# A change to a kernel

A Trainium2 kernel in raw Bass. Each change is traced through the code before it is run; then its result is given, and at the end why.

## The inputs

The reference program's inputs, by name, type and shape:

~~~text
x: float32 [3125, 128]
src: int32 [53125]
dst: int32 [53125]
edge_attr_128: float32 [53125, 128]
edge_type_32: int32 [53125]
edge_weight1: float32 [53125, 1]
L0_gnn_weight: float32 [8, 128, 128]
L0_gnn_w_comp: float32 [32, 8]
L0_gnn_bias_param: float32 [128]
L1_gnn_eps: float32 [1]
L1_gnn_W1: float32 [128, 256]
L1_gnn_b1: float32 [256]
L1_gnn_gamma: float32 [256]
L1_gnn_beta: float32 [256]
L1_gnn_W2: float32 [256, 128]
L1_gnn_b2: float32 [128]
~~~

## The kernel

This version passes the check below. Parts that the changes do not touch are left out, as marked.

~~~python
from contextlib import ExitStack
import concourse.bass as bass
from concourse import mybir
F32 = mybir.dt.float32
F16 = mybir.dt.float16
BF16 = mybir.dt.bfloat16
I32 = mybir.dt.int32
ALU = mybir.AluOpType
ACT = mybir.ActivationFunctionType
AX_X = mybir.AxisListType.X
AX_XY = mybir.AxisListType.XY
ENGINE = mybir.EngineType
P = 128
WIN = 20
GROUP = 8
UNIT = 2
# ... lines 17 to 23 stand in the diff
LN_EPS = 1e-5
BN_EPS = 1e-5
def gnn_resnorm_kernel(nc, x, src, dst, edge_attr, etype, norm, weight, w_comp, bias0,
                       eps, w1, b1, gamma, beta, w2, b2, out):
    N, F = x.shape
    E = src.shape[0]
    B = weight.shape[0]
    R = w_comp.shape[0]
    H = w1.shape[1]
    assert F == P and H == 2 * P and R == 32
    T = -(-E // P)
    U = T // UNIT
    GU = GROUP // UNIT
    FRESH = E - (T - 1) * P
    TQ = T // 4
    assert T == 4 * TQ and T % (GROUP * RING) == 0 and 0 < FRESH <= P
    GROUPS = T // GROUP
    NP = N + WIN - 1
    WIDE = 125
    WIDES = -(-N // WIDE)
    assert WIDES * WIDE <= NP and 4 * WIDE <= 512
# ... lines 45 to 47 left out
    assert CHUNKS % 2 == 0 and 0 < REST <= P
    PQ = 13
    PIECES = TQ // PQ
    assert TQ % PQ == 0 and PIECES == 8 and GROUP <= PQ and PQ * 4 * B <= 512 and PQ >= GROUP
    HIGHS = -(-N // P)
    KEYS = HIGHS * WIN
    FAR = 4096.0
    PAIRS = GROUPS // PAIR
    BLOCKS = PAIRS // BLOCK
    ROW = F + P // 2
    assert PAIR * GROUP * P <= 2048 and KEYS <= 512 and FAR > KEYS and BLOCKS % 2 == 1
    PU = PAIR * GU
    RU = RING * GU
    assert T == U * UNIT and 4 % UNIT == 0
    assert GROUPS == PAIR * PAIRS and PAIRS == BLOCK * BLOCKS and RING == PAIR * BLOCK and BLOCK * SPREAD <= 512
    assert HIGHS * SPREAD % GROUP == 0
    x_table = nc.dram_tensor("x_table", (N, ROW), F32, kind="Internal").ap()
    relations = nc.dram_tensor("relations", (4, TQ, P), F16, kind="Internal").ap()
    adjacency = nc.dram_tensor("adjacency", (P, PAIRS, HIGHS * SPREAD), F16, kind="Internal").ap()
    x1_table = nc.dram_tensor("x1_table", (N, F), F32, kind="Internal").ap()
    with ExitStack() as ctx:
        def sb(name, shape, dt=F32):
            return ctx.enter_context(nc.sbuf_tensor(name, shape, dt))
        def sem(name):
            return ctx.enter_context(nc.semaphore(name))
        attrs = sb("attrs", [P, 2 * GROUP, F])
        weighted = sb("weighted", [P, 2, GROUP, B, WIN])
        weighted_flat = weighted[:, :, :, :, :].rearrange("p s t b n -> p (s t b n)")
        rows_a = attrs[0:TQ, :, :].rearrange("p (i q) f -> p i q f", q=4)
        rows_b = weighted_flat[0:TQ, :].rearrange("p (i q f) -> p i q f", q=4, f=F)
# ... lines 78 to 82 left out
        rel_t = sb("rel_t", [P, T])
        norm_t = sb("norm_t", [P, T])
        key_t = sb("key_t", [P, T])
        base_row = sb("base_row", [1, GROUPS, 2, GU], I32)
# ... lines 87 to 89 left out
        coef = sb("coef", [P, T, B])
        coef_flat = coef[:, :, :].rearrange("p t b -> p (t b)")
        adj_flat = sb("adj_flat", [P, max(2 * HIGHS * SPREAD, 4 * PQ * P + 2 * T)], F16)
        adj_ring = adj_flat[:, 0:2 * HIGHS * SPREAD].rearrange("p (s n) -> p s n", s=2)
        assert B * WIDE <= B * F
# ... lines 95 to 97 left out
        etype16_rows = coef_flat[0:TQ, 4 * P:6 * P].bitcast(F16).rearrange("p (q e) -> p q e", q=4)
        high_row, unit_row, step_row = (coef_flat[0:1, (8 + 2 * i) * P:(8 + 2 * i) * P + U] for i in range(3))
        assert U <= 2 * P
# ... lines 101 to 107 left out
        ident16 = sb("ident16", [P, P], F16)
        iota_key = sb("iota_key", [P, KEYS], F16)
        iota_win = sb("iota_win", [P, WIN])
# ... lines 111 to 117 left out
        WEIGHTS_END = WEIGHTS + B * F + 2 * H
        assert WEIGHTS_END <= (T - RING * GROUP) * B
        w_base = coef_flat[:, WEIGHTS:WEIGHTS + B * F].rearrange("p (b o) -> p b o", b=B)
        w1_sb = coef_flat[:, WEIGHTS + B * F:WEIGHTS + B * F + H]
        w2_sb = coef_flat[:, WEIGHTS + B * F + H:WEIGHTS_END].rearrange("p (j o) -> p j o", j=2)
# ... lines 123 to 129 left out
        sums_flat = sb("sums_flat", [P, (B + 1) * NP + SPREAD])
        sums = sums_flat[:, 0:(B + 1) * NP].rearrange("p (b n) -> p b n", n=NP)
        key_hot = etype_hot_flat[:, 0:KEYRING * UNIT * KEYS // 2].bitcast(F16).rearrange("p (s t n) -> p s t n", t=UNIT, n=KEYS)
        x1_t = etype_hot_flat[:, 0:N]
        gathered = sb("gathered", [P, RING * GROUP, ROW])
        gathered_flat = gathered[:, :, :].rearrange("p t f -> p (t f)")
        src_slots = sb("src_slots", [P, RING * GROUP], I32)
        hot = sb("hot", [P, 2, GROUP, WIN])
        wide_hot_sb = weighted_flat[:, B * F + 2 * H:B * F + 2 * H + WIDE]
        wide_weighted = weighted_flat[:, 0:B * WIDE] \
            .rearrange("p (b n) -> p b n", n=WIDE)
        node_stage = attrs[:, 0:2 * CT, :].rearrange("p (s t) f -> p s t f", s=2)
        layer_stage = attrs[:, 2 * CT:4 * CT, :].rearrange("p (s t) f -> p s (t f)", s=2)
        out_stage = gathered_flat[:, 0:HIGHS * F].rearrange("p (t f) -> p t f", f=F)
        x_stage = gathered_flat[:, HIGHS * 3 * F // 2:HIGHS * 3 * F // 2 + 2 * CHUNK] \
            .rearrange("p (s t f) -> p s t f", s=2, f=F)
        x1_parts = gathered_flat[:, 0:HIGHS * 3 * F // 2].bitcast(BF16).rearrange("p (h c f) -> p h c f", c=3, f=F)
        left = coef[:, 0:2 * CHUNK // B, :].rearrange("p (s t) b -> p s (t b)", s=2).rearrange("p s (t f) -> p s t f", f=F)
        adj_blocks = [buffer.rearrange("p (g h n) -> p g h n", g=BLOCK, n=SPREAD) for buffer in
                      (adj_flat[:, 0:BLOCK * HIGHS * SPREAD], sums_flat[:, 0:BLOCK * HIGHS * SPREAD // 2].bitcast(F16))]
# ... lines 150 to 158 left out
        ln_part = sb("ln_part", [P, 2, CT, 6])
        ln_mv = sb("ln_mv", [P, 2, CT, 2])
        ln_std = sb("ln_std", [P, 2, CT])
        ln_rstd = sb("ln_rstd", [P, 2, CT])
        ln_shift = sb("ln_shift", [P, 2, CT])
        psum = ctx.enter_context(nc.psum_tensor("psum", [P, 8, 512], F32))
        def unit_psum(u):
# ... lines 166 to 173 stand in the diff
            return adj_ring[:, p % 2, :].rearrange("p (h n) -> p h n", n=SPREAD)
        const_ready = sem("const_ready")
        src_in = sem("src_in")
        rows_in = sem("rows_in")
        norm_in = sem("norm_in")
        comp_zeroed = sem("comp_zeroed")
        comp_in = sem("comp_in")
# ... lines 181 to 192 left out
        etype_rows_in = sem("etype_rows_in")
        etype16_ready = sem("etype16_ready")
        relations_out = sem("relations_out")
        etype_in = [sem(f"etype_in{i}") for i in range(4)]
        hot_built = sem("hot_built")
        coef_mm = sem("coef_mm")
        coef_ready = sem("coef_ready")
# ... lines 200 to 206 stand in the diff
        added = sem("added")
        keys_ready = sem("keys_ready")
        adj_zeroed = sem("adj_zeroed")
        counts_copied = sem("counts_copied")
        counts_added = sem("counts_added")
        adj_out = [sem(f"adj_out{i}") for i in range(2)]
        table_ready = sem("table_ready")
# ... lines 214 to 257 left out
        def wait_alone(engine, semaphore, value):
            engine.wait_ge(semaphore, value)
            engine.sem_inc(passed, 1)
        def read_flag(engine, which):
            engine.wait_ge(flag_ready, 1)
            return nc.values_load(wide_flag[0:1, 0:1], engines=(which,), min_val=0, max_val=1,
                                  skip_runtime_bounds_check_because="a comparison's result")
        def chunk_pipeline(engine, *stages, order=None):
            def step(k, s):
                for lag in order or range(len(stages)):
                    stage = stages[lag]
                    if stage is None or isinstance(k, int) and not 0 <= k - lag <= CHUNKS:
                        continue
                    rest = isinstance(k, int) and k - lag == CHUNKS
# ... lines 272 to 276 left out
            with engine.Fori(whole // 2, CHUNKS // 2) as i:
# ... lines 278 to 281 left out
        def late(k):
            return isinstance(k, int) and k >= CHUNKS - 2
        def tiles_of(n):
            return [(i, min(P, n - i * P)) for i in range(-(-n // P))]
        def span(k, n):
            return bass.ds(k * CHUNK, n)
# ... lines 288 to 290 left out
        def _(sp):
            for s in range(2):
                sp.sem_inc(x1_out[s], 16)
# ... lines 294 to 304 left out
            sp.dma_start(x_table[0:full, F:ROW].rearrange("(h p) f -> p h f", p=P),
                         ident16[:, :].bitcast(F32).unsqueeze(1).to_broadcast([P, HIGHS - 1, P // 2])
                         ).then_inc(table_ready, 16)
            sp.dma_start(x_table[full:N, F:ROW], ident16[0:N - full, :].bitcast(F32)).then_inc(table_ready, 16)
# ... lines 309 to 313 left out
            with sp.Fori(0, PIECES // 4) as i:
                for s in range(4):
                    wait_alone(sp, hot_built, i * 4 + s + 1)
                    for q in range(4):
                        sp.dma_start(etype_bc[32 * q:32 * q + 32, s, :],
                                     relations[q, bass.ds((i * 4 + s) * PQ, PQ), :].rearrange("t e -> (t e)")
                                     .partition_broadcast(32)).then_inc(etype_in[s], 16)
            wide = read_flag(sp, ENGINE.SP)
            with sp.If(wide < 1):
                def load_attrs(g):
                    if g >= 2:
                        sp.wait_ge(sums_mm, (g - 1) * GU)
                    lo = g % 2 * GROUP
                    last = g + 1 == GROUPS
                    sp.dma_start(attrs[:, lo:lo + GROUP - 1, :],
                                 attr_tiles[:, g * GROUP:g * GROUP + GROUP - 1, :]).then_inc(attrs_in[g % 2], 16)
                    sp.dma_start(attrs[:, lo + GROUP - 1, :],
# ... lines 331 to 337 stand in the diff
                load_attrs(1)
                for g in range(GROUPS):
                    if g + 2 < GROUPS:
                        load_attrs(g + 2)
                    if g % PAIR == PAIR - 1:
                        store_adjacency(g // PAIR)
                for s in range(2):
                    sp.wait_ge(adj_out[s], 16 * (GROUPS // RING))
                def load_block(b, s):
                    wait_alone(sp, nbr_mm, b + 1)
                    sp.dma_start(adj_blocks[s].rearrange("p g h n -> p (g h n)"),
                                 adjacency[:, bass.ds(b * BLOCK, BLOCK), :].rearrange("p g n -> p (g n)")
                                 ).then_inc(adj_in[s], 16)
                load_block(0, 0)
            with sp.Else():
                def load_attr(t, rows):
                    wait_alone(sp, wide_tile[0], t + 1)
                    sp.dma_start(attrs[:, 0, :], rows).then_inc(wide_attr, 16)
                with sp.Fori(0, T - 1) as t:
                    load_attr(t, edge_attr[bass.ds(t * P, P), :])
                load_attr(T - 1, edge_attr[last_edges, :])
            sp.wait_ge(round_done[0], 1)
            def rows_of(table, k, n):
                if n == CHUNK:
                    return table[bass.ds(k * CHUNK, CHUNK), :].rearrange("(t p) f -> p t f", p=P)
# ... lines 363 to 373 left out
            with sp.Fori(0, CHUNKS // 2 - 1) as i:
# ... lines 375 to 386 left out
            with sp.If(wide < 1):
                with sp.Fori(1, BLOCKS // 2) as i:
# ... lines 389 to 391 left out
            def store_out(k, s, n):
                wait_alone(sp, out_ready, (k + 2) * CT + len(tiles_of(n)))
                sp.dma_start(rows_of(out, k, n), out_stage[:, bass.ds(k * CT, CT), :] if n == CHUNK
# ... lines 395 to 398 left out
        def _(pool):
# ... lines 400 to 405 left out
            nc.gpsimd.iota(iota_win[:, :], [[1, WIN]], base=0, channel_multiplier=0, **IMPRECISE).then_inc(const_ready, 1)
# ... lines 407 to 409 left out
            for q in range(4):
                pool.wait_ge(const_ready, 6 + q)
                nc.gpsimd.iota(relation_col[32 * q:32 * q + 32, :], [[1, 1]], base=0, channel_multiplier=1,
                               **IMPRECISE).then_inc(const_ready, 1)
            pool.wait_ge(const_ready, 10)
            nc.gpsimd.iota(iota_key[:, :], [[1, KEYS]], base=0, channel_multiplier=0, **IMPRECISE).then_inc(const_ready, 1)
            nc.gpsimd.memset(zero_col[:, :], 0.0).then_inc(const_ready, 1)
# ... lines 417 to 423 stand in the diff
                        bass.IndirectOffsetOnAxis(src_i[:, t:t + 1], 0)).then_inc(gather_in[u % RU], 16)
            pool.wait_ge(src_i_ready, 1)
            pool.wait_ge(table_ready, 48)
            for u in range(RU):
                gather_unit(u)
            wide = read_flag(pool, ENGINE.Pool)
            with pool.If(wide < 1):
                for u in range(RU, U):
                    gather_unit(u)
            with pool.Else():
                for s in range(RU):
                    pool.wait_ge(gather_in[s], 16 * UNIT)
                for r, table in enumerate((x_table, x1_table)):
# ... lines 437 to 440 left out
                    with pool.Fori(0, T) as t:
                        wait_alone(pool, wide_slot[r], t + 1)
                        pool.indirect_dma_start(
                            gathered[:, 0, 0:table.shape[1]], None, table[:, :],
                            bass.IndirectOffsetOnAxis(src_slots[:, 0:1], 0)).then_inc(wide_gather[r], 16)
        @block.scalar
        def _(act):
            act.sem_inc(agg_relu, 2)
            act.sem_inc(out_ready, 2 * CT)
            act.sem_inc(x1_t_ready, 2)
            act.sem_inc(hidden_ready, 4)
            act.dma_start(x_table[:, 0:F], x[:, :]).then_inc(table_ready, 16)
# ... lines 453 to 456 left out
            nc.scalar.activation(ident16[:, :], ident[:, :], ACT.Copy).then_inc(ident_ready, 1)
            act.wait_ge(const_ready, 13)
            nc.scalar.activation(sums_flat[:, :], zero_col[:, 0:1].to_broadcast([P, (B + 1) * NP + SPREAD]),
                                 ACT.Copy).then_inc(zeroed, 1)
# ... lines 461 to 466 left out
            act.dma_start(eps_col[:, :], eps.partition_broadcast(P)).then_inc(weights_in, 16)
            wide = read_flag(act, ENGINE.Activation)
            def load_weights():
                act.dma_start(w_base, weight.rearrange("b i o -> i b o")).then_inc(weights_in, 16)
                act.dma_start(w1_sb, w1[:, :]).then_inc(weights_in, 16)
                act.dma_start(w2_sb, w2.rearrange("(j p) o -> p j o", p=P)).then_inc(weights_in, 16)
            def zero_adjacency(s, j):
# ... lines 474 to 512 stand in the diff
                        act.wait_ge(gather_in[s], 16 * UNIT)
                    with act.Fori(0, T) as t:
                        act.wait_ge(wide_tile[r], t + 1)
                        nc.scalar.activation(src_slots[:, 0:1], src_i[:, bass.ds(t, 1)], ACT.Copy).then_inc(wide_slot[r], 1)
            wide_slots(0)
            with act.If(wide > 0):
                act.wait_ge(round_done[0], 1)
                load_weights()
            def relu_agg(k, s, n):
                act.wait_ge(agg_mm, k + 1)
                act.wait_ge(agg_turned, k + 1)
                nc.scalar.activation(layer_stage[:, s, 0:n], psum[:, s, 0:n], ACT.Relu,
# ... lines 525 to 532 left out
            def keep_x1(k, s, n):
                act.wait_ge(x1_turned, k + 3)
                nc.scalar.activation(x1_t[:, span(k, n)], psum[:, 4 + s, 0:n], ACT.Copy).then_inc(x1_t_ready, 1)
# ... lines 536 to 540 left out
            def keep_hidden(k, s, n):
                act.wait_ge(hidden_mm, k + 1)
                for j in range(2):
                    nc.scalar.activation(hidden[:, j, span(k, n)], psum[:, 2 * s + j, 0:n], ACT.Identity,
# ... lines 545 to 554 left out
            def normalise_out(k, s, n):
                act.wait_ge(shift_ready, k + 1)
                for i, rows in tiles_of(n):
                    nc.scalar.activation(out_stage[0:rows, bass.ds(k * CT + i, 1), :].rearrange("p t f -> p (t f)"),
                                         psum[0:rows, 2 + s, i * P:(i + 1) * P], ACT.Identity,
                                         bias=ln_shift[0:rows, s, i:i + 1],
                                         scale=ln_rstd[0:rows, s, i:i + 1]).then_inc(out_ready, 1)
            chunk_pipeline(act, relu_hidden, None, deviations(1), normalise_out, order=(0, 3, 2))
# ... lines 563 to 568 stand in the diff
            pe.sem_inc(out_mm, 2)
            pe.sem_inc(out_turned, 2)
            def turn(rows, bank):
                turned_rows = psum[:, bank, 0:T].rearrange("p (t q) -> p q t", q=4)
                for q in range(4):
                    last = nc.tensor.transpose(turned_rows[:, q, :], rows[:, q, :], ident[0:TQ, 0:TQ])
                return last
# ... lines 576 to 579 left out
            for bank, col in ((4, base_col), (5, high_col)):
                unit_rows = psum[0:1, bank, 0:U].rearrange("p (t h) -> p h t", h=2)
                for h in range(2):
                    last = nc.tensor.matmul(unit_rows[:, h, :], col[:, h:h + 1],
                                            ident[0:TQ, 0:TQ], start=True, stop=True)
            last.then_inc(cols_turned, 1)
# ... lines 586 to 589 left out
            def coefficient_products(m, s):
                pe.wait_ge(hot_built, m + 5)
                pe.wait_ge(coef_ready, m + 1)
                for j in range(PQ):
                    for part in range(3):
                        last = nc.tensor.matmul(psum[:, 6 + s % 2, j * 4 * B:(j + 1) * 4 * B],
                                                etype_hot[:, s, j * P:(j + 1) * P], comp_parts[:, part, :],
                                                start=(part == 0), stop=(part == 2))
                last.then_inc(coef_mm, 1)
            pe.wait_ge(norm_in, 16 * 3)
            turn(norm_rows, 0).then_inc(norm_turned, 1)
            pe.wait_ge(comp_split, 1)
            with pe.Fori(0, PIECES // 4) as i:
                for s in range(4):
                    coefficient_products(i * 4 + s, s)
# ... lines 605 to 641 stand in the diff
                    pe.wait_ge(x1_t_ready, k + 1)
                    for i, rows in tiles_of(REST if k == CHUNKS else CHUNK):
                        for c in range(3):
                            last = nc.tensor.matmul(psum[:, 4 + k % 2, i * P:i * P + rows],
                                                    x1_parts[0:rows, k * CT + i, c, :], ident16[0:rows, 0:rows],
                                                    start=(c == 0), stop=(c == 2))
                    last.then_inc(x1_turned, 1)
            def neighbours():
                def block_sums(i, b, s, first=False):
                    pe.wait_ge(adj_in[s], i * 16 + 16)
                    pe.wait_ge(nbr_added, b * BLOCK + BLOCK + 1)
# ... lines 653 to 655 left out
                    for h in range(HIGHS):
                        if first and h >= (CHUNKS - 2) * CT and h % CT == 0:
                            pe.wait_ge(parts_ready, h // CT + 1)
                        for c in range(3):
                            last = nc.tensor.matmul(psum[:, s, 0:BLOCK * SPREAD], x1_parts[:, h, c, :],
                                                    adj_blocks[s][:, :, h, :], start=(h + c == 0),
                                                    stop=(h == HIGHS - 1 and c == 2))
                    last.then_inc(nbr_mm, 1)
# ... lines 664 to 666 left out
                with pe.Fori(1, BLOCKS // 2) as i:
# ... lines 668 to 670 left out
            def edge_round(r):
                with pe.If(wide < 1):
                    if r == 0:
                        narrow_sums()
                    else:
                        neighbours()
                with pe.Else():
                    if r == 1:
                        turn_late_x1()
                    with pe.Fori(0, T) as t:
# ... lines 681 to 683 left out
                        with pe.Fori(0, WIDES) as w:
                            if r == 0:
                                pe.wait_ge(wide_select, t * WIDES + w + 1)
                                for h in range(B // 4):
                                    nc.tensor.matmul(psum[:, h, 0:4 * WIDE], gathered[:, 0, 0:F],
                                                     wide_weighted[:, 4 * h:4 * h + 4, :], start=True, stop=True)
                                last = nc.tensor.matmul(wide_psum(B), attrs[:, 0, :], wide_hot_sb[:, :],
                                                        start=True, stop=True)
                            else:
                                pe.wait_ge(wide_hot[r], t * WIDES + w + 1)
                                last = nc.tensor.matmul(wide_psum(B), gathered[:, 0, 0:F], wide_hot_sb[:, :],
                                                        start=True, stop=True)
                            last.then_inc(wide_mm[r], 1)
            edge_round(0)
            pe.wait_ge(round_done[0], 1)
            def turn_chunk(bank, source, n):
                for i, rows in tiles_of(n):
                    last = nc.tensor.transpose(psum[0:rows, bank, i * P:(i + 1) * P],
                                               source[:, i * P:i * P + rows], ident[:, :])
                return last
            def through_bases(k, s, n):
                pe.wait_ge(agg_relu, k + 1)
                for b in range(B):
                    last = nc.tensor.matmul(psum[:, s, 0:n], w_base[:, b, :], sums[:, b, span(k, n)],
                                            start=(b == 0), stop=(b == B - 1))
                last.then_inc(agg_mm, 1)
# ... lines 710 to 713 left out
            def turn_x1(k, s, n):
# ... lines 715 to 718 left out
                for i in range(CT):
                    last = nc.tensor.transpose(psum[:, 4 + s, i * P:(i + 1) * P], node_stage[:, s, i, :], ident[:, :])
                last.then_inc(x1_turned, 1)
# ... lines 722 to 724 left out
            def into_hidden(k, s, n):
                pe.wait_ge(hidden_ready, k * 2 + 2)
                for j in range(2):
                    last = nc.tensor.matmul(psum[:, 2 * s + j, 0:n], w1_sb[:, j * P:(j + 1) * P],
                                            sums[:, B, span(k, n)], start=True, stop=True)
                last.then_inc(hidden_mm, 1)
# ... lines 731 to 733 left out
            def into_out(k, s, n):
                pe.wait_ge(relu_ready, k * 2 + 2)
                pe.wait_ge(out_t_ready, k + 1)
                for j in range(2):
                    last = nc.tensor.matmul(psum[:, s, 0:n], w2_sb[:, j, :], relu_stage[:, s, j, 0:n],
                                            start=(j == 0), stop=(j == 1))
                last.then_inc(out_mm, 1)
# ... lines 741 to 744 left out
            chunk_pipeline(pe, into_out, turn_out)
        @block.vector
        def _(dve):
            steps = [0]
            def link(instruction):
                steps[0] += 1
                instruction.then_inc(prep, 1)
# ... lines 752 to 757 stand in the diff
            dve.sem_inc(wide_tile[0], 1)
            dve.sem_inc(wide_tile[1], 1)
            dve.sem_inc(x1_ready, 2 * CT)
            dve.sem_inc(res_ready[0], 2)
            dve.sem_inc(out_t_ready, 2)
            dve.wait_ge(src_in, 16 * 3)
            nc.vector.tensor_copy(srcf_rows[:, :, :], src_rows[:, :, :]).then_inc(srcf_ready, 1)
# ... lines 765 to 771 left out
            nc.vector.tensor_copy(src_i[:, :], psum[:, 0, 0:T]).then_inc(src_i_ready, 1)
# ... lines 773 to 781 left out
            link(nc.vector.tensor_tensor(by_unit(rel_rows), by_unit(dstf_rows),
                                         base_col[:, :].unsqueeze(2).to_broadcast([TQ, 2, UNIT * P]), ALU.subtract))
            nc.vector.scalar_tensor_tensor(key_rows, high_rows, float(WIN), rel_rows, ALU.mult,
                                           ALU.add).then_inc(rows_ready, 1)
            def relation_hot(i, m, s):
                dve.wait_ge(etype_in[s], i * 64 + 64)
                dve.wait_ge(coef_mm, m + 1)
                nc.vector.tensor_scalar(etype_hot[:, s, :], etype_bc[:, s, :], relation_col[:, 0:1], None,
                                        ALU.is_equal).then_inc(hot_built, 1)
            def coefficients(m, s):
                dve.wait_ge(coef_mm, m + 5)
                nc.vector.tensor_tensor(
                    coef[:, m * PQ * 4:(m + 1) * PQ * 4, :],
                    psum[:, 6 + s % 2, 0:PQ * 4 * B].rearrange("p (t b) -> p t b", b=B),
                    norm_t[:, m * PQ * 4:(m + 1) * PQ * 4].unsqueeze(2).to_broadcast([P, PQ * 4, B]),
# ... lines 797 to 809 stand in the diff
                relation_hot(0, s, s)
            dve.wait_ge(relations_out, 16)
            dve.wait_ge(norm_turned, 1)
            nc.vector.tensor_copy(norm_t[:, :], psum[:, 0, 0:T])
            dve.wait_ge(cols_turned, 1)
            nc.vector.tensor_copy(unit_row[:, :], psum[0:1, 4, 0:U])
            link(nc.vector.tensor_copy(high_row[:, :], psum[0:1, 5, 0:U]))
            unit_bases = unit_row[:, :].rearrange("p (g j) -> p g j", j=GU)
            in_pairs = lambda ap: ap.rearrange("p (g h) j -> p g h j", h=PAIR)
            ahead, behind = base_row[:, :, 0, :], base_row[:, :, 1, :]
            nc.vector.tensor_copy(ahead, unit_bases)
            nc.vector.tensor_tensor(in_pairs(behind), in_pairs(unit_bases),
                                    in_pairs(unit_bases)[:, :, 0:1, 0:1].to_broadcast([1, PAIRS, PAIR, GU]),
# ... lines 823 to 827 left out
            link(nc.vector.tensor_tensor(step_row[:, 0:U - 1], unit_row[:, 1:U], unit_row[:, 0:U - 1], ALU.subtract))
            link(nc.vector.tensor_reduce(extremes[:, 3:4], step_row[:, 0:U - 1], AX_X, ALU.max))
            link(nc.vector.tensor_tensor(step_row[:, 0:U - 1], unit_row[:, 1:U], high_row[:, 0:U - 1], ALU.subtract))
            link(nc.vector.tensor_reduce(extremes[:, 4:5], step_row[:, 0:U - 1], AX_X, ALU.min))
            nc.vector.tensor_scalar(flags[:, 0:1], extremes[:, 0:1], float(WIN), None, ALU.is_ge)
            nc.vector.tensor_scalar(flags[:, 1:2], extremes[:, 1:2], float(SPREAD - WIN + 1), None, ALU.is_ge)
            nc.vector.tensor_scalar(flags[:, 2:3], extremes[:, 2:3], 0.0, None, ALU.is_lt)
            nc.vector.tensor_scalar(flags[:, 3:4], extremes[:, 3:4], float(WIN), None, ALU.is_ge)
# ... lines 836 to 838 left out
            def columns():
                nc.vector.tensor_copy(rel_t[:, :], psum[:, 1, 0:T])
                nc.vector.tensor_copy(key_t[:, :], psum[:, 3, 0:T])
                nc.vector.tensor_copy(dst_t[:, :], psum[:, 2, 0:T])
                dve.wait_ge(const_ready, 13)
                link(nc.vector.tensor_scalar(own_col[:, :], iota_col[:, :], float(P - FRESH), None, ALU.is_ge))
                last_cols = [cols[:, T - 1:T] for cols in (rel_t, key_t, dst_t)]
                for last_col in last_cols:
                    last = nc.vector.tensor_scalar(last_col, last_col, FAR, own_col[:, 0:1], ALU.add, ALU.mult)
                link(last)
                for last_col in last_cols:
                    last = nc.vector.tensor_scalar(last_col, last_col, -FAR, None, ALU.add)
                link(last)
            for s in range(2, 4):
                relation_hot(0, s, s)
            for s in range(4):
                coefficients(s, s)
# ... lines 856 to 906 stand in the diff
                        base_row[0:1, :, 0, :].rearrange("p (g h) j -> p g h j", h=PAIR)[:, bass.ds(b * BLOCK, BLOCK), 0, 0],
                        engines=(ENGINE.DVE,), min_val=0,
                        max_val=N - 1, skip_runtime_bounds_check_because="bases are node numbers")[1]
                    dve.wait_ge(nbr_mm, b + 3)
                    for j in range(BLOCK):
                        window = sums_flat[:, bass.ds(firsts[j] + B * NP, SPREAD)]
                        dve.wait_ge(nbr_added, b * BLOCK + 2 * BLOCK + 1 + j)
                        nc.vector.tensor_tensor(window, psum[:, s, j * SPREAD:(j + 1) * SPREAD], window,
                                                ALU.add).then_inc(nbr_added, 1)
                with dve.Fori(0, BLOCKS // 2) as i:
# ... lines 917 to 919 left out
                dve.wait_ge(nbr_added, PAIRS + 2 * BLOCK + 1)
            def edge_round(r):
                with dve.If(wide < 1):
                    if r == 0:
                        narrow_sums()
                    else:
                        neighbours()
                with dve.Else():
                    adds = 2 if r == 0 else 1
                    with dve.Fori(0, T) as t:
                        with dve.Fori(0, WIDES) as w:
                            j = t * WIDES + w
                            dve.wait_ge(wide_add[r], j * adds + 1)
                            nc.vector.tensor_scalar(wide_hot_sb[:, :], iota_wide[:, :], wide_starts[:, bass.ds(w, 1)],
                                                    dst_t[:, bass.ds(t, 1)], ALU.add, ALU.is_equal).then_inc(wide_hot[r], 1)
                            if r == 0:
                                dve.wait_ge(wide_hot[r], j + 1)
                                nc.vector.tensor_tensor(
                                    wide_weighted[:, :, :], wide_hot_sb[:, :].unsqueeze(1).to_broadcast([P, B, WIDE]),
                                    coef[:, bass.ds(t, 1), :].rearrange("p t b -> p (t b)").unsqueeze(2)
                                    .to_broadcast([P, B, WIDE]), ALU.mult).then_inc(wide_select, 1)
                            dve.wait_ge(wide_mm[r], j + 1)
                            if r == 0:
                                window = sums[:, 0:B, bass.ds(w * WIDE, WIDE)].rearrange("p (h b) n -> p h b n", b=4)
                                nc.vector.tensor_tensor(
                                    window, psum[:, 0:B // 4, 0:4 * WIDE].rearrange("p h (b n) -> p h b n", b=4),
                                    window, ALU.add).then_inc(wide_add[r], 1)
                            window = sums[:, B, bass.ds(w * WIDE, WIDE)]
                            nc.vector.tensor_tensor(window, wide_psum(B), window, ALU.add).then_inc(wide_add[r], 1)
                        dve.sem_inc(wide_tile[r], 1)
                    dve.wait_ge(wide_add[r], T * WIDES * adds + 1)
                dve.sem_inc(round_done[r], 1)
# ... lines 952 to 958 left out
            def normalise(r, k, s, n, source, target, signal):
# ... lines 960 to 963 left out
                for i, rows in tiles_of(n):
                    nc.vector.tensor_scalar(target(i, rows), source(i, rows), ln_mv[0:rows, s, i, 0:1],
                                            ln_rstd[0:rows, s, i:i + 1], ALU.subtract, ALU.mult).then_inc(signal, 1)
            def first_residual(k, s, n):
# ... lines 968 to 970 left out
                if not (isinstance(k, int) and k == CHUNKS):
                    dve.wait_ge(x1_turned, k + 1)
                c, rows = len(tiles_of(n)), min(n, P)
                nc.vector.tensor_tensor(node_stage[0:rows, s, 0:c, :],
                                        psum[0:rows, 2 + s, 0:c * P].rearrange("p (t f) -> p t f", f=F),
                                        x_stage[0:rows, s, 0:c, :], ALU.add).then_inc(res_ready[0], 1)
# ... lines 977 to 981 left out
            def split(k, s, n):
                c, rows = len(tiles_of(n)), min(n, P)
                x1, rest = node_stage[0:rows, s, 0:c, :], left[0:rows, s, 0:c, :]
                part = [x1_parts[0:rows, bass.ds(k * CT, c), i, :] for i in range(3)]
# ... lines 986 to 998 left out
            link(nc.vector.tensor_scalar(one_eps[:, :], eps_col[:, :], 1.0, None, ALU.add))
            def add_own(k, s, n):
                dve.wait_ge(x1_t_ready, k + 3)
                total = sums[:, B, span(k, n)]
                nc.vector.scalar_tensor_tensor(total, x1_t[:, span(k, n)], one_eps[:, 0:1], total,
                                               ALU.mult, ALU.add).then_inc(own_added, 1)
# ... lines 1005 to 1007 left out
            def hidden_stats(k, s, n):
                dve.wait_ge(hidden_ready, k * 2 + 6)
                for j in range(2):
                    nc.vector.bn_stats(bn_part[:, j, bass.ds(k, 1), :].rearrange("p a c -> p (a c)"),
# ... lines 1012 to 1021 left out
            def second_residual(k, s, n):
                dve.wait_ge(out_mm, k + 3)
                dve.wait_ge(out_turned, k + 1)
                nc.vector.scalar_tensor_tensor(layer_stage[:, s, 0:n], psum[:, s, 0:n], b2_col[:, 0:1],
                                               x1_t[:, span(k, n)], ALU.add, ALU.add).then_inc(out_t_ready, 1)
            def out_tile(s, i, rows):
                return psum[0:rows, 2 + s, i * P:(i + 1) * P]
# ... lines 1029 to 1060 left out
~~~

## The check

Each version is built for the chip and then run in the instruction-level simulator with its race detector on. The run must end, and the outputs must be finite and agree with the reference within bounds. A version can fail by a data race, a semaphore race, a deadlock, NaN or inf, wrong values, a read of memory that it has not written, or a refusal by the build. The simulator fills memory that was never written with NaN and refuses most reads of bytes that still belong to an earlier tile. The race detector takes semaphore waits and drains, with what follows from them, as order. Queue order serves between TensorE's matmuls and transposes, except in the row-tile case below; on another engine it does not order a compute instruction's write after an earlier compute instruction's read, whatever the distance. It also counts as data races, when nothing orders them, two engines on one PSUM bank and 32-partition quadrant, reads included; two matmuls from different row tiles of one tiling mode into one bank and quadrant; and two Pool instructions in which different Q7 cores both read or both write the same 16 partitions, the cores being counted from each operand's start partition. A wait on an engine's compute instruction covers its earlier compute instructions. Most reads of SBUF or PSUM bytes last written under another tensor's name are refused, padding included.

## Change 1, to the kernel above

~~~diff
--- before.py
+++ after.py
@@ -17,7 +17,9 @@
 RING = 4
 PAIR = 2
 KEYRING = 4
+AHEAD = 3
 SLOTS = 4
+COUNTS = 2
 SPREAD = 144
 BLOCK = 2
 CHUNK = 512
@@ -166,8 +168,12 @@
             return psum[:, u % SLOTS, 0:(B + 1) * WIN].rearrange("p (b n) -> p b n", n=WIN)
         def wide_psum(b):
             return psum[:, b // 4, (b % 4) * WIDE:(b % 4 + 1) * WIDE]
+        def hot_psum(g):
+            return psum[:, 6 + g % 2, 0:GROUP * WIN].rearrange("p (t n) -> p t n", n=WIN)
+        def win_psum(g):
+            return psum[:, 6 + g % 2, GROUP * WIN:GROUP * WIN + WIN]
         def adj_psum(u):
-            return psum[:, 4 + u % SLOTS, 0:KEYS]
+            return psum[:, 4 + u % COUNTS, 0:KEYS]
         def adj_counts(u):
             return adj_psum(u).rearrange("p (h n) -> p h n", n=WIN)
         def pair_counts(p):
@@ -200,7 +206,9 @@
         zeroed = sem("zeroed")
         gather_in = [sem(f"gather_in{i}") for i in range(RU)]
         attrs_in = [sem(f"attrs_in{i}") for i in range(2)]
+        win_ready = sem("win_ready")
         hot_ready = sem("hot_ready")
+        hot_copied = sem("hot_copied")
         select_ready = sem("select_ready")
         counts_mm = sem("counts_mm")
         sums_mm = sem("sums_mm")
@@ -331,7 +339,7 @@
                                  edge_attr[last_edges, :] if last else
                                  edge_attr[(g * GROUP + GROUP - 1) * P:(g + 1) * GROUP * P, :]).then_inc(attrs_in[g % 2], 16)
                 def store_adjacency(p):
-                    sp.wait_ge(counts_added, p * (PU - 1) + PU - 1)
+                    sp.wait_ge(counts_added, (p + 1) * PU + COUNTS)
                     sp.dma_start(adjacency[:, p:p + 1, :].rearrange("p g n -> p (g n)"),
                                  adj_ring[:, p % 2, :]).then_inc(adj_out[p % 2], 16)
                 load_attrs(0)
@@ -417,7 +425,7 @@
             nc.gpsimd.memset(ln_eps_col[:, :], LN_EPS).then_inc(const_ready, 1)
             def gather_unit(u):
                 if u >= RU:
-                    pool.wait_ge(counts_mm, u - RU + 1)
+                    pool.wait_ge(counts_mm, u - RU + 2)
                 for t in range(u * UNIT, (u + 1) * UNIT):
                     pool.indirect_dma_start(
                         gathered[:, t % (RING * GROUP), :], None, x_table[:, :],
@@ -474,39 +482,46 @@
                 size = HIGHS * SPREAD // GROUP
                 nc.scalar.activation(adj_ring[:, s, j * size:(j + 1) * size], zero_col[:, 0:1].to_broadcast([P, size]),
                                      ACT.Copy).then_inc(adj_zeroed, 1)
-            def copy_counts(u):
-                p, j = u // PU, u % PU
-                if u % GU == 0:
-                    offsets = nc.values_load_multi_w_load_instructions(
-                        base_row[0:1, u // GU, 1, :], engines=(ENGINE.Activation,), min_val=0, max_val=SPREAD - WIN,
-                        skip_runtime_bounds_check_because="the flag says so")[1]
-                    places[:] = offsets
-                counts, target = adj_counts(u), pair_counts(p)
-                if j == 0:
-                    act.wait_ge(adj_zeroed, (p + 1) * GROUP)
-                else:
-                    act.wait_ge(counts_copied, u)
-                act.wait_ge(counts_mm, u + 1)
-                if j == 0:
-                    nc.scalar.activation(target[:, :, 0:WIN], counts, ACT.Copy).then_inc(counts_copied, 1)
-                else:
-                    nc.scalar.activation(target[:, :, bass.ds(places[u % GU] + 1, WIN - 1)], counts[:, :, 1:WIN],
-                                         ACT.Copy).then_inc(counts_copied, 1)
-            places = [None] * GU
+            def copy_hot(g, s):
+                act.wait_ge(select_ready, g + 1)
+                nc.scalar.activation(hot[:, s % 2, :, :], hot_psum(s), ACT.Copy).then_inc(hot_copied, 1)
+            def counts_round(i, last):
+                for s in range(RU):
+                    u, p, j = i * RU + s, s // PU, s % PU
+                    g = i * RING + s // GU
+                    if s % GU == 0:
+                        offsets = nc.values_load_multi_w_load_instructions(
+                            base_row[0:1, bass.ds(g, 1), 1, :].rearrange("p g j -> p (g j)"),
+                            engines=(ENGINE.Activation,), min_val=0, max_val=SPREAD - WIN,
+                            skip_runtime_bounds_check_because="the flag says so")[1]
+                    if j == 0:
+                        act.wait_ge(adj_zeroed, (i * BLOCK + p + 1) * GROUP)
+                    act.wait_ge(counts_copied, u + COUNTS)
+                    act.wait_ge(counts_mm, u + 2)
+                    nc.scalar.activation(pair_counts(p)[:, :, bass.ds(offsets[s % GU] + 1, WIN - 1)],
+                                         adj_counts(s)[:, :, 1:WIN], ACT.Copy).then_inc(counts_copied, 1)
+                    if not (last and p == 1):
+                        if j == 0:
+                            if p == 1:
+                                act.wait_ge(adj_out[0], i * 16 + 16)
+                            elif not (isinstance(i, int) and i == 0):
+                                act.wait_ge(adj_out[1], i * 16)
+                        zero_adjacency(1 - p, j)
+                    if s % GU == GU - 1 and not (last and s // GU >= 2):
+                        copy_hot(g + 2, s // GU)
             with act.If(wide < 1):
+                act.sem_inc(counts_copied, COUNTS)
                 act.wait_ge(coef_ready, PIECES + 2)
                 for j in range(GROUP):
                     zero_adjacency(0, j)
-                for u in range(U):
-                    p, j = u // PU, u % PU
-                    copy_counts(u)
-                    if p + 1 < PAIRS:
-                        if j == 0 and p >= 1:
-                            act.wait_ge(adj_out[(p + 1) % 2], 16 * ((p + 1) // 2))
-                        zero_adjacency((p + 1) % 2, j)
-                    if u == U - RU:
-                        act.wait_ge(select_ready, GROUPS - RING)
-                        load_weights()
+                for g in range(2):
+                    copy_hot(g, g)
+                counts_round(0, False)
+                with act.Fori(1, GROUPS // RING - 1) as i:
+                    counts_round(i, False)
+                act.wait_ge(select_ready, GROUPS - RING)
+                load_weights()
+                counts_round(GROUPS // RING - 1, True)
             def wide_slots(r):
                 with act.If(wide > 0):
                     for s in range(RU):
@@ -563,6 +578,7 @@
         @block.tensor
         def _(pe):
             pe.sem_inc(x1_turned, 2)
+            pe.sem_inc(counts_mm, 1)
             pe.sem_inc(coef_mm, 4)
             pe.sem_inc(nbr_mm, 2)
             pe.sem_inc(agg_turned, 2)
@@ -605,37 +621,36 @@
             wide = read_flag(pe, ENGINE.PE)
             def narrow_sums():
                 pe.wait_ge(coef_ready, PIECES + 2)
-                def sums_of_unit(u):
-                    g, s = u // GU, u // GU % 2
-                    pe.wait_ge(gather_in[u % RU], (u // RU + 1) * 16 * UNIT)
-                    if u % GU == 0:
-                        pe.wait_ge(attrs_in[s], (g // 2 + 1) * 32)
+                def sums_of_unit(i, s):
+                    g, h = i * RING + s // GU, s // GU % 2
+                    pe.wait_ge(gather_in[s], i * 16 * UNIT + 16 * UNIT)
+                    if s % GU == 0:
+                        pe.wait_ge(attrs_in[h], i * 64 + s // GU // 2 * 32 + 32)
                         pe.wait_ge(select_ready, g + 1)
-                    if u >= SLOTS:
-                        pe.wait_ge(added, u - SLOTS + 1)
-                    ps = unit_psum(u)
-                    for i in range(UNIT):
-                        nc.tensor.matmul(ps[:, 0:B, :], gathered[:, (u * UNIT + i) % (RING * GROUP), 0:F],
-                                         weighted[:, s, (u * UNIT + i) % GROUP, :, :],
-                                         start=(i == 0), stop=(i == UNIT - 1))
-                    for i in range(UNIT):
-                        j = (u * UNIT + i) % GROUP
-                        last = nc.tensor.matmul(ps[:, B, :], attrs[:, s * GROUP + j, :], hot[:, s, j, :],
-                                                start=(i == 0), stop=(i == UNIT - 1))
+                        pe.wait_ge(hot_copied, g + 1)
+                    pe.wait_ge(added, i * RU + s + 1)
+                    ps = unit_psum(s)
+                    for j in range(UNIT):
+                        nc.tensor.matmul(ps[:, 0:B, :], gathered[:, s * UNIT + j, 0:F],
+                                         weighted[:, h, s % GU * UNIT + j, :, :],
+                                         start=(j == 0), stop=(j == UNIT - 1))
+                    for j in range(UNIT):
+                        last = nc.tensor.matmul(ps[:, B, :], attrs[:, h * GROUP + s % GU * UNIT + j, :],
+                                                hot[:, h, s % GU * UNIT + j, :], start=(j == 0), stop=(j == UNIT - 1))
                     last.then_inc(sums_mm, 1)
-                def counts_of_unit(u):
-                    pe.wait_ge(keys_ready, (u + 1) * UNIT)
-                    if u >= SLOTS:
-                        v = u - SLOTS
-                        pe.wait_ge(counts_copied, v + 1)
-                        pe.wait_ge(counts_added, v - v // PU)
-                    for i in range(UNIT):
-                        last = nc.tensor.matmul(adj_psum(u), gathered[:, (u * UNIT + i) % (RING * GROUP), F:ROW].bitcast(F16),
-                                                key_hot[:, u % KEYRING, i, :], start=(i == 0), stop=(i == UNIT - 1))
+                def counts_of_unit(i, s):
+                    u = i * RU + s
+                    pe.wait_ge(keys_ready, u * UNIT + UNIT)
+                    pe.wait_ge(counts_copied, u + 1)
+                    pe.wait_ge(counts_added, u + 1)
+                    for j in range(UNIT):
+                        last = nc.tensor.matmul(adj_psum(s), gathered[:, s * UNIT + j, F:ROW].bitcast(F16),
+                                                key_hot[:, s % KEYRING, j, :], start=(j == 0), stop=(j == UNIT - 1))
                     last.then_inc(counts_mm, 1)
-                for u in range(U):
-                    sums_of_unit(u)
-                    counts_of_unit(u)
+                with pe.Fori(0, GROUPS // RING) as i:
+                    for s in range(RU):
+                        sums_of_unit(i, s)
+                        counts_of_unit(i, s)
             def turn_late_x1():
                 for k in range(CHUNKS - 2, CHUNKS + 1):
                     pe.wait_ge(parts_ready, k + 1)
@@ -752,6 +767,8 @@
                 dve.wait_ge(prep, steps[0])
             dve.sem_inc(hot_built, 4)
             dve.sem_inc(coef_ready, 2)
+            dve.sem_inc(added, SLOTS)
+            dve.sem_inc(counts_added, COUNTS)
             dve.sem_inc(nbr_added, 2 * BLOCK + 1)
             dve.sem_inc(wide_add[0], 1)
             dve.sem_inc(wide_add[1], 1)
@@ -797,13 +814,13 @@
                     ALU.mult).then_inc(coef_ready, 1)
             def places_hot(g, s):
                 nc.vector.tensor_tensor(
-                    hot[:, s % 2, :, :], rel_t[:, g * GROUP:(g + 1) * GROUP].unsqueeze(2).to_broadcast([P, GROUP, WIN]),
-                    iota_win[:, :].unsqueeze(1).to_broadcast([P, GROUP, WIN]), ALU.is_equal).then_inc(hot_ready, 1)
+                    hot_psum(s), rel_t[:, bass.ds(g * GROUP, GROUP)].unsqueeze(2).to_broadcast([P, GROUP, WIN]),
+                    win_psum(s).unsqueeze(1).to_broadcast([P, GROUP, WIN]), ALU.is_equal).then_inc(hot_ready, 1)
             def weight_hot(g, s):
                 dve.wait_ge(hot_ready, g + 1)
                 nc.vector.tensor_tensor(
-                    weighted[:, s % 2, :, :, :], hot[:, s % 2, :, :].unsqueeze(2).to_broadcast([P, GROUP, B, WIN]),
-                    coef[:, g * GROUP:(g + 1) * GROUP, :].unsqueeze(3).to_broadcast([P, GROUP, B, WIN]),
+                    weighted[:, s % 2, :, :, :], hot_psum(s).unsqueeze(2).to_broadcast([P, GROUP, B, WIN]),
+                    coef[:, bass.ds(g * GROUP, GROUP), :].unsqueeze(3).to_broadcast([P, GROUP, B, WIN]),
                     ALU.mult).then_inc(select_ready, 1)
             dve.wait_ge(const_ready, 10)
             for s in range(2):
@@ -856,51 +873,60 @@
                 relation_hot(1, 4 + s, s)
                 if s == 0:
                     columns()
-                if s == 1:
-                    dve.wait_ge(coef_ready, 4)
-                    for g in range(2):
-                        places_hot(g, g)
-                        weight_hot(g, g)
             for s in range(4):
                 coefficients(4 + s, s)
             dve.wait_ge(coef_ready, PIECES + 2)
+            for s in range(2):
+                nc.vector.tensor_copy(win_psum(s), iota_win[:, :]).then_inc(win_ready, 1)
+            dve.wait_ge(win_ready, 2)
+            for g in range(2):
+                places_hot(g, g)
+                weight_hot(g, g)
             dve.wait_ge(zeroed, 1)
             wide = read_flag(dve, ENGINE.DVE)
-            def keys_hot(u):
-                if u >= KEYRING:
-                    dve.wait_ge(counts_mm, u - KEYRING + 1)
+            def keys_hot(u, s):
                 for i in range(UNIT):
-                    t = u * UNIT + i
-                    nc.vector.tensor_scalar(key_hot[:, u % KEYRING, i, :], iota_key[:, :], key_t[:, t:t + 1],
+                    nc.vector.tensor_scalar(key_hot[:, s % KEYRING, i, :], iota_key[:, :],
+                                            key_t[:, bass.ds(u * UNIT + i, 1)],
                                             None, ALU.is_equal).then_inc(keys_ready, 1)
-            def narrow_sums():
-                for u in range(KEYRING - 1):
-                    keys_hot(u)
-                for u in range(U):
-                    g, p, k = u // GU, u // PU, u % GU
+            def sums_round(i, last):
+                def share(s):
+                    u = i * RU + s
+                    dve.wait_ge(counts_copied, u + COUNTS + 1)
+                    dve.wait_ge(counts_added, u + COUNTS)
+                    shared = pair_counts(s // PU)[:, :, bass.ds(shares[s % GU], 1)]
+                    nc.vector.tensor_tensor(shared, adj_counts(s)[:, :, 0:1], shared, ALU.add).then_inc(counts_added, 1)
+                for s in range(RU):
+                    u, g, k = i * RU + s, i * RING + s // GU, s % GU
                     if k == 0:
                         places = nc.values_load_multi_w_load_instructions(
-                            base_row[0:1, g, :, :].rearrange("p h j -> p (h j)"), engines=(ENGINE.DVE,), min_val=0,
+                            base_row[0:1, bass.ds(g, 1), :, :].rearrange("p g h j -> p (g h j)"),
+                            engines=(ENGINE.DVE,), min_val=0,
                             max_val=N - 1, skip_runtime_bounds_check_because="bases are node numbers")[1]
                         shares = [nc.s_assert_within(place, 0, SPREAD - WIN, skip_runtime_bounds_check_because=
                                                      "the flag says so") for place in places[GU:2 * GU]]
                     dve.wait_ge(sums_mm, u + 1)
                     window = sums[:, :, bass.ds(places[k], WIN)]
-                    if u:
-                        dve.wait_ge(added, u)
-                    nc.vector.tensor_tensor(window, unit_psum(u), window, ALU.add).then_inc(added, 1)
-                    if k == GU - 1 and g + 2 < GROUPS:
-                        places_hot(g + 2, g)
-                        weight_hot(g + 2, g)
-                    if u + KEYRING - 1 < U:
-                        keys_hot(u + KEYRING - 1)
-                    if u % PU:
-                        dve.wait_ge(counts_copied, u + 1)
-                        if u % PU > 1:
-                            dve.wait_ge(counts_added, u - 1 - u // PU)
-                        shared = pair_counts(p)[:, :, bass.ds(shares[k], 1)]
-                        nc.vector.tensor_tensor(shared, adj_counts(u)[:, :, 0:1], shared, ALU.add).then_inc(counts_added, 1)
-                dve.wait_ge(added, U)
+                    dve.wait_ge(added, u + SLOTS)
+                    nc.vector.tensor_tensor(window, unit_psum(s), window, ALU.add).then_inc(added, 1)
+                    if not (last and s + AHEAD >= RU):
+                        dve.wait_ge(counts_mm, u + AHEAD - KEYRING + 2)
+                        keys_hot(u + AHEAD, s + AHEAD)
+                    if k:
+                        share(s - 1)
+                    if k == GU - 1:
+                        if not (last and s // GU >= 2):
+                            dve.wait_ge(hot_copied, g + 1)
+                            places_hot(g + 2, s // GU)
+                            weight_hot(g + 2, s // GU)
+                        share(s)
+            def narrow_sums():
+                for u in range(AHEAD):
+                    keys_hot(u, u)
+                with dve.Fori(0, GROUPS // RING - 1) as i:
+                    sums_round(i, False)
+                sums_round(GROUPS // RING - 1, True)
+                dve.wait_ge(added, U + SLOTS)
             def neighbours():
                 def block(b, s):
                     firsts = nc.values_load_multi_w_load_instructions(
~~~

### Trace

1. The diff, hunk by hunk.
 - Constants `AHEAD = 3` and `COUNTS = 2`.
 - `hot_psum`/`win_psum` take banks 6 and 7 (columns 0..159 and 160..179). `adj_psum` shrinks from banks 4..7 to 4..5.
 - New semaphores `win_ready` and `hot_copied`.
 - SP: new value for the `counts_added` wait before an adjacency store.
 - Pool: the gather wait on `counts_mm` is one higher.
 - ACT: `copy_hot` (PSUM to `hot`) and `counts_round`; the first unit of a pair loses its full-width copy; `Fori` replaces the unrolled loop.
 - PE: `counts_mm` gets a head start of 1; `sums_of_unit`/`counts_of_unit` run in a `Fori`.
 - DVE: head starts for `added` (4) and `counts_added` (2); `places_hot` writes PSUM; `weight_hot` reads it; the first two groups move after all coefficients; `sums_round` runs in a `Fori`.

2. Sizes. PQ=13 and PIECES=8 give TQ=104, T=416, GROUPS=52, U=208, GU=4, PU=8, RU=16, PAIRS=26 and 13 rounds. Since `PQ * 4 * B <= 512` and B//4 banks are used, B=8 fits. 16 is a multiple of 4 and 2, so `unit_psum(s)`, `adj_psum(s)` and `s % KEYRING` name the same slots as with u. 180 columns fit a 512-column bank.

3. Operand legality. `places_hot` takes `rel_t` (SBUF) and `win_psum` (PSUM) and writes fp32 PSUM. `weight_hot` takes `hot_psum` and `coef` (SBUF). The Trainium skill's PSUM page allows VectorE at most one PSUM tensor input and 4-byte writes; both hold. `copy_hot` is a ScalarE read of PSUM into fp32 SBUF. `win_psum` is written by two `tensor_copy`s before `dve.wait_ge(win_ready, 2)`. Closed.

4. Banks 6 and 7 held coefficient products. Can the window copy meet PE or an earlier DVE read there? `dve.wait_ge(coef_ready, PIECES + 2)` needs all eight coefficient reads, each behind `coef_mm`. Closed.

5. `hot` and the PSUM ring. Group 0: `places_hot` and `weight_hot` in bank 6 raise `select_ready` to 1; ACT copies after `select_ready >= 1`, when DVE is in bank 7. Group 2 goes to bank 6 only after `dve.wait_ge(hot_copied, g + 1)` with g=0, so copy 0 is done and, through it, the DVE read by `weight_hot(0)`. Middle, i=5, s=7: g=21, wait 22, group 23 in bank 7, same parity. Last, i=12: groups 50 and 51 come from s=3 and s=7; s//GU>=2 is skipped on both engines. Does ACT overwrite `hot` while PE reads? `copy_hot(g+2)` waits `select_ready >= g+3`, raised by a DVE instruction issued after `sums_mm >= 4(g+1)`. PE waits `hot_copied >= g+1`. No collision and no write after an unordered read.

6. `added`. PE waits u+1 with 4 given, so u-3 real adds, which covers unit u-4, the last user of the bank. DVE waits u+4, so all earlier adds are done. The end waits 212 = U+SLOTS.

7. Keys. Prologue fills units 0..2. In unit u, `counts_mm >= u + 1` with 1 given means u real counts, so unit u-1 is done; `keys_hot(u+3)` reuses its slot. At u=0 the wait is 1, met by the head start. Last round stops at s=12, key unit 207. PE waits `keys_ready >= 2u+2`. Gather: u=16 waits 2, so unit 0's counts, and on PE its earlier sums. Exact.

8. Counts ring of two. PE for u waits `counts_copied >= u+1` and `counts_added >= u+1`, each 2 in hand, so units through u-2 are copied and shared. ACT waits `counts_copied >= u+2` (own earlier copies) and `counts_mm >= u+2` (unit u). `share(u)` waits `counts_copied >= u+3`, that is copy u done, then `counts_added >= u+2`. So ACT and DVE never read one bank together: copy u+1 is in the other bank, and copy u+2 needs PE u+2, which needs share u. Closed.

9. Can the shallower ring deadlock? PE counts u needs share u-2. DVE issues that in iteration u-1 (k=1..3), or at the end of iteration u-2 when that is k=3. Up to share u-2, iteration u-1 needs sums u-1 and counts u-2 from PE, both earlier on PE. Group edge u=3: DVE does share 2, waits `hot_copied >= 1` (copied at ACT's start), makes group 2, then share 3. ACT copies counts 3 first, then blocks on `select_ready >= 3`, which DVE raises before share 3. Counts 3 needs share 1, issued in iteration 2. PE sums 4 needs groups 0 and 1 only. No cycle.

10. Adjacency values. At j=0 the old copy wrote columns 0..19; now 1..19 come from ACT and column 0 from `share`. Is the j=0 offset 0? `behind` subtracts the pair's own first base, so yes. Column 0 holds zero first: ACT waits `adj_zeroed >= (2i+p+1)*8`, eight zeroings per pair. Share u's column lies below copy u+1's, which start at offset+1 of an equal or larger base. Offsets up to 124 end at column 143. Shares happen once each: k=1 does 0, k=2 does 1, k=3 does 2 and 3.

11. Zeroing and stores. SP stores pair p after `counts_added >= 8(p+1)+2`, all eight shares. Zeroing slot 1 in round i waits `adj_out[1] >= 16i` (pairs through 2i-1); slot 0 waits 16i+16 (pair 2i). The final round zeroes only for pair 25. SP's preceding `load_attrs(2p+3)` needs sums through pair p, which PE can finish. 13 stores per slot meet the 208 wait.

12. Other loop arithmetic. `attrs_in[h]` at i=3, s=8: 192+32+32=256; group 14 is the eighth in slot 0, 8*32=256. `gather_in[s]`: 32(i+1). `load_weights` waits 48 as before, after round 11, when groups through 49 are already selected. Register-indexed `values_load`, waits and `key_t[:, bass.ds(...)]` scalars match forms in `neighbours` and the wide loop; `bass.ds(g, 1)` leaves three or four dims matching each rearrange.

13. Handover. The final share (unit 207, bank 5, formerly bank 7) is not covered by `added`. Bank 5 is next written by `turn_x1`, which transposes `node_stage`; DVE fills that later, so a wait on that data covers the share. Its wait is in omitted lines. Banks 6 and 7 end with `copy_hot(51)`, which PE waited on.

14. Wide branch. `weight_hot(1)` is now followed by `wide_hot_sb`'s first write with no DVE completion wait between. Both are DVE writes in one FIFO, which the stated check does not take as order. `wide_weighted` waits on `wide_hot`. This stays a small doubt.

15. Weighing. No count is off by one in any trip traced. The riskiest new access is `places_hot` reusing a bank ACT reads, closed by `dve.wait_ge(hot_copied, g + 1)`; next is the two-bank counts ring, closed by `pe.wait_ge(counts_added, u + 1)`. Residual doubt lies in the wide write order, the omitted `turn_x1` wait and register pressure in the loops. A pass is forecast.

Verdict before the run: it passes the check (chance of passing: 80 in 100).

### Result

The version passed the check. It also gave the right result on a Trainium2 chip.

## Why change 1 passed

A near version failed with a data race:

~~~text
PsumBankConflict: PSUM bank conflict (core 0): Activation READ(psum) and the earlier DVE READ(psum) both use PSUM bank 0, partitions 0-31, and nothing orders them: the earlier instruction is DVE instruction #61 and engine Activation is only synchronized with DVE instructions through #60.
Prior Instruction I-4738 : DVE TensorTensor wait:S[hot_ready]>=1 out=[dt.float32@weighted_set:[[2560, 128], [1, 1280]]] in=[dt.float32@psum_set+192:[[4096, 128], [20, 8], [0, 8], [1, 20]], dt.float32@coef_set:[[3328, 128], [1, 64], [0, 20]]] op=AluOpType.mult  update:S[select_ready]++1
[cut]
~~~

From that version to this one (the hunks that bear on the fault; 8 others are left out):

~~~diff
--- before.py
+++ after.py
@@ -169,9 +170,9 @@
             return psum[:, b // 4, (b % 4) * WIDE:(b % 4 + 1) * WIDE]
         def hot_psum(g):
-            return psum[:, g % 2, 192:192 + GROUP * WIN].rearrange("p (t n) -> p t n", n=WIN)
-        win_psum = psum[:, 2, 192:192 + WIN]
-        assert (B + 1) * WIN <= 192 and 192 + GROUP * WIN <= 512
+            return psum[:, 6 + g % 2, 0:GROUP * WIN].rearrange("p (t n) -> p t n", n=WIN)
+        def win_psum(g):
+            return psum[:, 6 + g % 2, GROUP * WIN:GROUP * WIN + WIN]
         def adj_psum(u):
-            return psum[:, 4 + u % SLOTS, 0:KEYS]
+            return psum[:, 4 + u % COUNTS, 0:KEYS]
         def adj_counts(u):
             return adj_psum(u).rearrange("p (h n) -> p h n", n=WIN)
@@ -483,5 +484,5 @@
                                      ACT.Copy).then_inc(adj_zeroed, 1)
             def copy_hot(g, s):
-                act.wait_ge(hot_ready, g + 1)
+                act.wait_ge(select_ready, g + 1)
                 nc.scalar.activation(hot[:, s % 2, :, :], hot_psum(s), ACT.Copy).then_inc(hot_copied, 1)
             def counts_round(i, last):
~~~

The likeliest break is two engines reading one PSUM bank. Each group's hot mask sits in PSUM; `weight_hot` on DVE reads it, and `copy_hot` on ACT reads it into `hot`. Data flow does not order these two reads, but the check counts reads of one bank and quadrant by two engines as a race. The Trainium skill's PSUM page says a ScalarE read with a VectorE read collides on trn2 as well.

The near version had `act.wait_ge(hot_ready, g + 1)`. `hot_ready` is raised by `places_hot`, so the copy was ordered after the mask's write only. The message names DVE #61, a multiply waiting `hot_ready` at 1 and updating `select_ready`: `weight_hot` of group 0. ACT was synchronized only through #60, likely `places_hot`. The ACT instruction is not printed; `copy_hot` of group 0 is likely.

Here `act.wait_ge(select_ready, g + 1)` waits for that multiply. The reverse direction is held by `dve.wait_ge(hot_copied, g + 1)` before group g + 2 reuses the bank.

The near version's masks also shared banks 0 and 1 with `unit_psum`, which PE writes; that was likely a further conflict (not run). `psum[:, 6 + g % 2, 0:GROUP * WIN]` removes the sharing.

The trace in hindsight. The forecast was right. Step 5 decided it: "ACT copies after select_ready >= 1" is exactly the order the near version lacked, and its trips recount (i=5, s=7 gives g=21, wait 22, group 23). Step 15 ranks the reverse order, `hot_copied`, as riskiest; the near run broke on the order step 5 had closed. The two-bank counts ring of steps 8 and 9 recounts: PE's u + 1 with 2 given means units through u-2, and the run ended without deadlock. Step 13 rests on left-out lines for the wait before `turn_x1`. The doubt in step 14 is settled only if the check takes the wide branch, which is not printed.

To carry over. When a mask moves from SBUF into PSUM and two engines read it, check that one engine's read is ordered against the other's read of that bank, beyond both following the write: here the consumer's semaphore, `select_ready`, gives that order, and the producer's, `hot_ready`, does not.
